# A change to a kernel

A Trainium2 kernel in raw Bass. Each change is traced through the code before it is run; then its result is given, and at the end why.

## The inputs

From the reference program:

~~~python
kernel_name = 'mk_decoder_postln_d4_seqx_r8_7c8a6e'
~~~

The reference program's inputs, by name, type and shape:

~~~text
x: float32 [32, 128, 128]
ctx_512: float32 [32, 77, 64]
L0_attn_Wq: float32 [128, 128]
L0_attn_Wk: float32 [128, 128]
L0_attn_Wv: float32 [128, 128]
L0_attn_Wo: float32 [128, 128]
L0_xattn_Wq: float32 [128, 128]
L0_xattn_bq: float32 [128]
L0_xattn_Wk: float32 [64, 128]
L0_xattn_bk: float32 [128]
L0_xattn_Wv: float32 [64, 128]
L0_xattn_bv: float32 [128]
L0_ffn_Wfc_s: float32 [128, 512]
L0_ffn_bfc_s: float32 [512]
L0_ffn_Wproj_s: float32 [512, 128]
L0_ffn_bproj_s: float32 [128]
L0_ffn_Wr: float32 [128, 8]
L0_ffn_Wfc: float32 [8, 128, 512]
L0_ffn_bfc: float32 [8, 512]
L0_ffn_Wproj: float32 [8, 512, 128]
L0_ffn_bproj: float32 [8, 128]
L1_attn_Wq: float32 [4, 128, 128]
L1_attn_Wk: float32 [4, 128, 128]
L1_attn_Wv: float32 [4, 128, 128]
L1_attn_Wo: float32 [4, 128, 128]
L1_attn_bo: float32 [4, 128]
L1_attn_ln1_g: float32 [4, 128]
L1_attn_ln1_b: float32 [4, 128]
L1_attn_W1: float32 [4, 128, 512]
L1_attn_b1: float32 [4, 512]
L1_attn_W2: float32 [4, 512, 128]
L1_attn_b2: float32 [4, 128]
L1_attn_ln2_g: float32 [4, 128]
L1_attn_ln2_b: float32 [4, 128]
L1_xattn_Wq: float32 [128, 128]
L1_xattn_Wkv: float32 [256, 64]
L1_xattn_Wo: float32 [128, 128]
L1_ffn_gate_w: float32 [8, 128]
L1_ffn_gate_b: float32 [8]
L1_ffn_w0: float32 [8, 256, 128]
L1_ffn_b0: float32 [8, 256]
L1_ffn_w1: float32 [8, 256, 128]
L1_ffn_b1: float32 [8, 256]
L1_ffn_w2: float32 [8, 128, 256]
L1_ffn_b2: float32 [8, 128]
L2_attn_Wq: float32 [128, 128]
L2_attn_bq: float32 [128]
L2_attn_Wk: float32 [128, 128]
L2_attn_bk: float32 [128]
L2_attn_Wv: float32 [128, 128]
L2_attn_bv: float32 [128]
L2_attn_Wo: float32 [128, 128]
L2_attn_bo: float32 [128]
L2_xattn_ln1_g: float32 [128]
L2_xattn_ln1_b: float32 [128]
L2_xattn_ln2_g: float32 [128]
L2_xattn_ln2_b: float32 [128]
L2_xattn_a1_wq: float32 [16, 128, 32]
L2_xattn_a1_wk: float32 [16, 128, 32]
L2_xattn_a1_wv: float32 [16, 128, 32]
L2_xattn_a1_li1_w: float32 [512, 128]
L2_xattn_a1_li1_b: float32 [128]
L2_xattn_a1_lnx_g: float32 [128]
L2_xattn_a1_lnx_b: float32 [128]
L2_xattn_a1_lny_g: float32 [128]
L2_xattn_a1_lny_b: float32 [128]
L2_xattn_a1_ln3_g: float32 [128]
L2_xattn_a1_ln3_b: float32 [128]
L2_xattn_a1_li2_w: float32 [128, 512]
L2_xattn_a1_li2_b: float32 [512]
L2_xattn_a1_li3_w: float32 [512, 128]
L2_xattn_a1_li3_b: float32 [128]
L2_xattn_a2_wq: float32 [16, 128, 32]
L2_xattn_a2_wk: float32 [16, 64, 32]
L2_xattn_a2_wv: float32 [16, 64, 32]
L2_xattn_a2_li1_w: float32 [512, 128]
L2_xattn_a2_li1_b: float32 [128]
L2_xattn_a2_lnx_g: float32 [128]
L2_xattn_a2_lnx_b: float32 [128]
L2_xattn_a2_lny_g: float32 [64]
L2_xattn_a2_lny_b: float32 [64]
L2_xattn_a2_ln3_g: float32 [128]
L2_xattn_a2_ln3_b: float32 [128]
L2_xattn_a2_li2_w: float32 [128, 512]
L2_xattn_a2_li2_b: float32 [512]
L2_xattn_a2_li3_w: float32 [512, 128]
L2_xattn_a2_li3_b: float32 [128]
L2_ffn_weight: float32 [128, 128]
L3_attn_W_q: float32 [128, 128]
L3_attn_b_q: float32 [128]
L3_attn_W_k: float32 [128, 128]
L3_attn_b_k: float32 [128]
L3_attn_W_v: float32 [128, 128]
L3_attn_b_v: float32 [128]
L3_attn_W_o: float32 [128, 128]
L3_attn_b_o: float32 [128]
L3_attn_rel_k_table: float32 [5, 8]
L3_attn_rel_v_table: float32 [5, 8]
L3_xattn_Wq: float32 [128, 128]
L3_xattn_bq: float32 [128]
L3_xattn_Wk: float32 [64, 128]
L3_xattn_bk: float32 [128]
L3_xattn_Wv: float32 [64, 128]
L3_xattn_bv: float32 [128]
L3_ffn_Wq: float32 [128, 128]
L3_ffn_Wk: float32 [128, 128]
L3_ffn_Wv: float32 [128, 128]
L3_ffn_Wo: float32 [128, 128]
L3_ffn_bo: float32 [128]
L3_ffn_Wr: float32 [128, 8]
L3_ffn_We1: float32 [8, 128, 512]
L3_ffn_be1: float32 [8, 512]
L3_ffn_We2: float32 [8, 512, 128]
L3_ffn_be2: float32 [8, 128]
L3_ffn_ln1_g: float32 [128]
L3_ffn_ln1_b: float32 [128]
L3_ffn_ln2_g: float32 [128]
L3_ffn_ln2_b: float32 [128]
~~~

## The kernel

This version passes the check below. Parts that the changes do not touch are left out, as marked.

~~~python
from contextlib import ExitStack
import concourse.bass as bass
from concourse import mybir
F32 = mybir.dt.float32
BF16 = mybir.dt.bfloat16
ALU = mybir.AluOpType
ACT = mybir.ActivationFunctionType
AX_X = mybir.AxisListType.X
P = 128
BATCH = 32
CTX_LEN, CTX_DIM = 77, 64
CHAINS = 2
PER = 4
GROUP = CHAINS * PER
TOK = PER * P
CTOK = PER * CTX_LEN
HEADS = 16
EXPERTS = 8
# ... lines 19 to 23 left out
def small_entries():
# ... lines 25 to 30 left out
    out += [("L0_ffn_Wr", EXPERTS), ("L0_ffn_b1", 4 * (EXPERTS + 1)), ("L0_ffn_b2", EXPERTS + 1)]
# ... lines 32 to 35 left out
    out += [("L1_ffn_Wr", EXPERTS), ("L1_ffn_br", EXPERTS), ("L1_ffn_b0", 2 * EXPERTS),
            ("L1_ffn_b1", 2 * EXPERTS), ("L1_ffn_b2", EXPERTS)]
# ... lines 38 to 47 left out
    out += [("L3_ffn_bo", 1), ("L3_ffn_Wr", EXPERTS), ("L3_ffn_b1", 4 * EXPERTS), ("L3_ffn_b2", EXPERTS),
            ("L3_ffn_ln1_g", 1), ("L3_ffn_ln1_b", 1), ("L3_ffn_ln2_g", 1), ("L3_ffn_ln2_b", 1)]
    out += [("rope_cos_q", 128), ("rope_sin_q", 128), ("rope_cos_k", 128), ("rope_sin_k", 128), ("head_pick", HEADS),
            ("mask8", 4), ("mask16", 2), ("gate_pick", EXPERTS), ("lin_block", 64),
            ("descending", EXPERTS)]
    return out
def pieces():
# ... lines 55 to 57 left out
    for e in range(EXPERTS + 1):
# ... lines 59 to 63 left out
    for e in range(EXPERTS):
# ... lines 65 to 68 left out
    for e in range(EXPERTS):
# ... lines 70 to 78 left out
def sequence():
# ... lines 80 to 102 left out
    e = moe("L0_ffn", "x", e, shared=True, act=ACT.Gelu_apprx_tanh, glu=False, on="logits")
# ... lines 104 to 116 left out
    e = moe("L1_ffn", "x", e, shared=False, act=ACT.Silu, glu=True, on="logits")
# ... lines 118 to 143 left out
    e = moe("L3_ffn_moe", "y", e, shared=False, act=ACT.Gelu, glu=False, on="probs")
# ... lines 145 to 149 left out
def segments(seq):
    out, norms, prev = [], [], None
    for st in seq:
        if st["kind"] == "norm":
            norms.append(st)
            continue
# ... lines 156 to 191 left out
    def made(self, label, key, by=1):
        self.counts[label] = self.counts.get(label, 0) + by
        assert (label, key) not in self.seen, (label, key)
        self.seen[(label, key)] = self.counts[label]
        return self.sem(label), by
    def have(self, label, key):
        assert not self.known or (label, key) in self.known, (label, key)
        return self.sem(label), self.known.get((label, key), 1)
# ... lines 200 to 205 left out
        before = self.tenant.get(i)
# ... lines 207 to 209 left out
    def where(self, tile):
        return self.place[tile]
def decoder(nc, io, known):
# ... lines 213 to 225 left out
    C = range(CHAINS)
    S = range(PER)
    items = [(c, s) for c in C for s in S]
    with ExitStack() as ctx:
        def sb(name, shape, dt=F32):
            return ctx.enter_context(nc.sbuf_tensor(name, shape, dt))
        psum = [ctx.enter_context(nc.psum_tensor(f"bank{i}", [P, 512], F32)) for i in range(8)]
        banks = Banks(psum, {"flow": range(8), "scores": (0, 1, 2, 3), "turned": (4, 5), "attend": (6,), "wide": (7,),
                             "head": (4, 5)})
        small = sb("small", [P, small_cols])
        slots = [sb(f"slot{i}", [P, slot_cols]) for i in range(SLOTS)]
        def W(name, rows=P):
            if name in small_at:
                o, n = small_at[name]
                return small[0:rows, o:o + n]
            slot, o, n = big_at[name]
            return slots[slot][0:rows, o:o + n]
# ... lines 243 to 260 left out
        B = {}
# ... lines 262 to 268 left out
        silu = [(B["hn"][c], B["hn2"][c]) for c in C]
# ... lines 270 to 280 left out
        probs = [work[:, i, 0:2048].rearrange("p (r j t) -> p r j t", r=4, j=4) for i in range(2)]
        probsT = [sb(f"probsT{i}", [P, 4, 4, P]) for i in range(2)]
        hid = [work[:, c, 0:4 * TOK].rearrange("p (m t) -> p m t", m=4) for c in C]
# ... lines 284 to 295 left out
        gate = [sb(f"gate{c}", [P, PER, EXPERTS]) for c in C]
        gpick = sb("gpick", [P, EXPERTS, P], BF16)
        gsplit = [sb(f"gsplit{c}", [P, PER, 3, EXPERTS], BF16) for c in C]
        grest = [sb(f"grest{c}", [P, 2, PER, EXPERTS]) for c in C]
        gateT = [sb(f"gateT{c}", [P, TOK], BF16) for c in C]
        gtmp = [sb(f"gtmp{c}", [P, 8, PER, EXPERTS]) for c in C]
        gcol = [sb(f"gcol{c}", [P, 8, PER]) for c in C]
# ... lines 303 to 312 left out
        with nc.Block() as block:
# ... lines 314 to 317 left out
            def _(pool):
# ... lines 319 to 323 left out
                def keep(t, op, fill, base, step, per_row):
                    return nc.gpsimd.affine_select(out=t[:], in_=t[:], compare_op=op, fill=fill, base=base,
# ... lines 326 to 331 left out
                for c in C:
# ... lines 333 to 336 left out
                    nc.gpsimd.memset(gateT[c][:], 0.0)
# ... lines 338 to 340 left out
            def _(dve):
# ... lines 342 to 356 left out
                nc.vector.tensor_copy(gpick[:], W("gate_pick").unsqueeze(2).to_broadcast([P, EXPERTS, P]))
# ... lines 358 to 394 left out
                    nc.tensor.matmul(psum[2][:, i:i + 1], center[:], W(name), start=True, stop=True)
                for i, n in enumerate(out_bias):
                    ins = nc.tensor.matmul(psum[1][:, i:i + 1], W(n + "_Wo"), const_v[:, i:i + 1], start=True, stop=True)
                ins.then_inc(setup_sum, 1)
        ev = Events(nc, ctx, known)
        made, have = ev.made, ev.have
        def input_of(after, c):
            label, name = after
            return have(label + (str(c) if label.endswith("_loaded") else ""), (name, c))
        def cols(ap, s):
            return ap[:, s * P:(s + 1) * P]
        def turned_by(st, r):
            return "turned_v" if st["post"] or r in VECTOR_TURNS else "turned_s"
        def blocks(st):
            return range(2 if st["D"] == 16 else 4)
        def masked_keys(st, c, j):
            rows, nk = 64 if st["D"] == 16 else P, st["nk"]
            keys = B["k"][c][0:rows, 0:PER * nk].rearrange("p (s t) -> p s t", s=PER)
            return km[c][0:rows, :, j, 0:nk], keys, W("mask16" if st["D"] == 16 else "mask8", rows)[:, j:j + 1]
        def output_step(c):
            return min((c + 1) * PER + 2, GROUP + 1)
        segs = segments(seq)
        def norm_rings(seg, c, i):
            if c == 0 and i == 0:
                return ("scores", "scores") if seg["prev"]["kind"] == "mha" else ("flow", "flow")
            if seg["stage"] and seg["stage"]["kind"] == "mha":
                return ("attend", "wide") if c else ("scores", "scores")
# ... lines 422 to 427 stand in the diff
            return "k_copy_v" if c else "k_copy"
        def per_block(st):
            return 2 if st["D"] == 16 else 4
        def weight(st, n):
            return W(f"{st['name']}_W{n}", CTX_DIM if st["kv"] and n in "kv" else P)
        with nc.Fori(0, BATCH // GROUP) as g:
            with nc.Block() as block:
                @block.tensor
                def _(pe):
                    def arrived(piece):
                        pe.wait_ge(*have(f"weights{slot_of[piece]}", piece))
                    def bank(tile, freed_by, kind="flow"):
                        b, before = banks.take(kind, tile, freed_by)
                        if before is not None:
                            pe.wait_ge(*have(*before))
                        return b
                    idle = [0]
                    def warm(n, ring="flow"):
                        idle[0] += 1
                        b = bank(("warm", idle[0]), None, ring)
                        for _ in range(n):
                            nc.tensor.matmul(b[:], identb[:], mask["causal"][:].unsqueeze(1).to_broadcast([P, 4, P]),
                                             start=True, stop=True)
                    def fill(b, n):
                        for _ in range(n):
                            nc.tensor.matmul(b[:], identb[:], mask["causal"][:].unsqueeze(1).to_broadcast([P, 4, P]),
                                             start=True, stop=True)
                    def waiting(c, i):
                        return (2 * i + 1 if c else i) if i else 3 if c else 0
                    def centre(st, c, ring, i):
# ... lines 458 to 460 left out
                        b = bank(("centred", n, c), ("normed", (n, c)), ring)
                        fill(b, waiting(c, i))
# ... lines 463 to 466 left out
                    def variance(st, c, ring, i):
                        n, rows, w = st["name"], st.get("rows", P), st.get("cols", TOK)
                        b = bank(("variance", n, c), ("log_var", (n, c)), ring)
                        if st["centred"]:
                            fill(b, waiting(c, i) + 1)
                        if n == "L2_ffn_ln" and c:
                            fill(b, 3)
# ... lines 474 to 477 left out
                    def rows_of(st, n, c, src, w, rows, nk, width, ring="flow"):
                        b = bank(("v_raw", n, c), ("v", (n, c)), ring)
# ... lines 480 to 483 left out
                    def mha_head(st, c):
                        n, nk, D = st["name"], st["nk"], st["D"]
                        ring = "head" if c else "scores"
                        if c == 0:
                            warm(5 if st["linear"] or st["rel"] else 4, "turned")
# ... lines 489 to 497 left out
                        if D == 32:
                            for t in range(4):
                                b = bank(("q_raw", n, c, t), ("q", (n, c, t)), ring)
                                nc.tensor.matmul(b[:, 0:TOK], W(n + "_wq")[:, t * P:(t + 1) * P], src[:],
                                                 start=True, stop=True).then_inc(*made("q_raw", (n, c, t)))
                                b = bank(("k_raw", n, c, t), (k_copied(c), (n, c, t)), ring)
                                nc.tensor.matmul(b[:, 0:PER * nk], W(n + "_wk", rows)[:, t * P:(t + 1) * P],
                                                 kv[:], start=True, stop=True).then_inc(*made("k_raw", (n, c, t)))
                                b = bank(("v_raw", n, c, t), ("v", (n, c, t)), "wide" if c else ring)
# ... lines 507 to 511 left out
                        for which in ("q", "qs", "k", "ks") if st["rope"] else ("q", "k"):
                            b = bank((which + "_raw", n, c),
# ... lines 514 to 519 left out
                        if st["rel"]:
                            b = bank(("vT_raw", n, c), ("vT", (n, c)), "attend" if c else ring)
                            nc.tensor.matmul(b[:, 0:TOK], weight(st, "v"), src[:],
                                             start=True, stop=True).then_inc(*made("vT_raw", (n, c)))
                        if st["linear"]:
                            b = bank(("lin_raw", n, c), ("lin_shift", (n, c)), "attend" if c else ring)
# ... lines 526 to 529 left out
                        if st["rel"]:
                            b = bank(("diag_raw", n, c), ("diag", (n, c)), "attend" if c else ring)
                            if c == 0:
                                warm(8, "turned")
# ... lines 534 to 541 left out
                    def mha(st, second, then):
                        n, nk, D = st["name"], st["nk"], st["D"]
                        J = per_block(st)
                        def global_heads(c):
                            b = bank(("lin_qT", n, c), ("lin_qTs", (n, c)), "head")
# ... lines 547 to 550 left out
                            b = bank(("lin_sum", n, c), ("lin_ctx", (n, c)), "head")
# ... lines 552 to 556 left out
                        def scores(t):
                            c, s = items[t]
                            if t < 2:
                                warm(4 if t else 7 if st["rope"] else 5 if st["linear"] else 6, "turned")
# ... lines 561 to 568 left out
                            for r0 in range(0, len(blocks(st)), 2):
                                pair = (r0, r0 + 1)
                                if t == 0 and r0:
                                    warm(8 if st["rel"] else 6, "turned")
                                for r in pair:
                                    b = bank(("scores", n, c, s, r), ("probs", (n, c, s, r)), "scores")
# ... lines 575 to 594 left out
                        def turn(t):
                            c, s = items[t]
                            for r in blocks(st):
                                if r == 0 and (st["linear"] or st["rel"]):
                                    warm(1 if st["linear"] and t >= 2 else 4, "wide")
                                if r and between:
                                    warm(between, "wide")
                                b = bank(("turned", n, c, s, r), (turned_by(st, r), (n, c, s, r)), "turned")
                                pe.wait_ge(*have("probs", (n, c, s, r)))
                                for j in range(J):
                                    ins = nc.tensor.transpose(b[0:nk, j * P:(j + 1) * P], probs[t % 2][:, r, j, 0:nk],
                                                              ident[:])
                                ins.then_inc(*made("turned", (n, c, s, r)))
                        def turn_spread(t):
                            c, s = items[t]
                            if st["linear"] and t in (0, PER - 1):
                                warm(4 if t else 8, "wide")
                            b = bank(("wide_turned", n, c, s), ("wide_taken", (n, c, s)), "wide")
# ... lines 613 to 617 left out
                        def attend(t):
                            c, s = items[t]
                            pr = probsT[t % 2]
                            b = bank(("attended", n, c, s), ("context", (n, c, s)), "attend")
                            if t == GROUP - 1:
                                fill(b, 1 if D == 32 else 3)
# ... lines 624 to 642 left out
                            if st["linear"]:
                                if s == 0:
                                    warm(3, "turned")
# ... lines 646 to 650 left out
                        def output(c):
                            if D == 32 and c == 0:
                                arrived(n + "_out")
                            b = bank(("proj", n, c), ("residual", (n, c)), "attend" if c else "turned")
# ... lines 655 to 685 left out
                    def xattn_head(st, c):
                        n = st["name"]
                        if c == 0:
                            warm(4)
                        pe.wait_ge(*input_of(st["after"], c))
                        pe.wait_ge(*input_of(("ctx_loaded", ""), c))
                        b = bank(("q_raw", n, c), ("q", (n, c)))
                        nc.tensor.matmul(b[:, 0:TOK], W(n + "_Wq"), B["x"][c][:], start=True,
                                         stop=True).then_inc(*made("q_raw", (n, c)))
                        b = bank(("k_raw", n, c), ("k", (n, c)))
# ... lines 696 to 699 left out
                    def xattn(st, second, then):
                        n = st["name"]
                        def scores(c):
                            b = bank(("xscores", n, c), ("xexp", (n, c)))
# ... lines 704 to 712 left out
                        for c in C:
                            warm(1 if c else 6)
                            b = bank(("xturned", n, c), ("xprobsT", (n, c)))
# ... lines 716 to 719 left out
                        for c in C:
                            if c == 0:
                                warm(1)
                            b = bank(("xout", n, c), ("residual", (n, c)))
# ... lines 724 to 729 left out
                    def mlp(st, second, then):
                        n = st["name"]
                        def up(c, m):
                            b = bank(("hid_raw", n, c, m), ("hid", (n, c, m)))
                            nc.tensor.matmul(b[:, 0:TOK], W(st["W1"])[:, m * P:(m + 1) * P], B[st["src"]][c][:],
                                             start=True, stop=True).then_inc(*made("hid_raw", (n, c, m)))
# ... lines 736 to 741 left out
                        warm(4)
# ... lines 743 to 745 left out
                        for c in C:
                            b = bank(("proj", n, c), ("acc_taken" if st["adds"] else "residual", (n, c)))
                            for m in range(4):
                                pe.wait_ge(*have("hid", (n, c, m)))
                                ins = nc.tensor.matmul(b[:, 0:TOK], W(st["W2"])[:, m * P:(m + 1) * P], hid[c][:, m, :],
# ... lines 751 to 755 left out
                    def moe_head(st, c):
                        n, base = st["name"], "L3_ffn" if st["name"] == "L3_ffn_moe" else st["name"]
                        if c == 0 and st["shared"]:
                            warm(3)
                        pe.wait_ge(*input_of(st["after"], c))
                        b = bank(("logits", n, c), ("logits_in", (n, c)))
                        for s in S:
                            out = b[:, s * EXPERTS:(s + 1) * EXPERTS]
                            ins = nc.tensor.matmul(out, cols(B[st["src"]][c], s), W(base + "_Wr"), start=True,
                                                   stop=True)
                        ins.then_inc(*made("logits", (n, c)))
                        yield
                    def moe(st, second, then):
                        n, base = st["name"], "L3_ffn" if st["name"] == "L3_ffn_moe" else st["name"]
                        work_items = [(e, c) for e in range(EXPERTS + st["shared"]) for c in C]
                        def up(e, c):
                            src = B[st["src"]][c][:]
                            if c == 0:
                                arrived(f"{n}_{e}")
                            if st["glu"]:
                                for m in range(2):
                                    for w, lab, by in (("w1", "gate_raw", "silu"), ("w0", "hid_raw", "gated")):
                                        b = bank((lab, n, e, c, m), (by, (n, e, c, m)))
                                        nc.tensor.matmul(b[:, 0:TOK], W(f"{base}_{w}_{e}")[:, m * P:(m + 1) * P], src,
                                                         start=True, stop=True).then_inc(*made(lab, (n, e, c, m)))
                                    if e == c == m == 0:
                                        step(second)
                                return
                            for m in range(4):
                                b = bank(("hid_raw", n, e, c, m), ("hid", (n, e, c, m)))
                                nc.tensor.matmul(b[:, 0:TOK], W(f"{base}_W1_{e}")[:, m * P:(m + 1) * P], src,
                                                 start=True, stop=True).then_inc(*made("hid_raw", (n, e, c, m)))
                                if e == c == 0 and m == 1:
                                    step(second)
                        def gate_rows(c):
                            b = bank(("gate_rows", n, c), ("gateT", (n, c)))[:].bitcast(BF16)
                            pe.wait_ge(*have("gate", (n, c)))
                            for s in S:
# ... lines 794 to 807 stand in the diff
                            for m in range(M):
                                pe.wait_ge(*have("gated" if st["glu"] else "hid", (n, e, c, m)))
                                ins = nc.tensor.matmul(b[:, 0:TOK], w[:, m * P:(m + 1) * P], hid[c][:, m, :],
                                                       start=(m == 0), stop=(m == M - 1))
                                if m == M - 1:
                                    ins.then_inc(*made("expert", (n, e, c)))
                                if last and m in (M // 2 - 1, M - 1):
                                    step(then)
                        for i in range(len(work_items) + 1):
                            if i < len(work_items):
                                up(*work_items[i])
                            if i == 0:
# ... lines 820 to 831 stand in the diff
                            if c:
                                drain(second)
                            else:
                                warm(4)
                            pe.wait_ge(*input_of(st["after"], c))
                            b = bank(("proj", st["name"], c), ("residual", (st["name"], c)))
                            nc.tensor.matmul(b[:, 0:TOK], tern[:], B["x"][c][:], start=True,
                                             stop=True).then_inc(*made("proj", (st["name"], c)))
                    heads = dict(mha=mha_head, xattn=xattn_head, moe=moe_head)
                    def front(seg, c):
                        for i, st in enumerate(seg["norms"]):
                            centred_in, variance_in = norm_rings(seg, c, i)
                            centre(st, c, centred_in, i)
                            yield
                            variance(st, c, variance_in, i)
                            yield
                        if not seg["norms"]:
                            yield
                            yield
                        if seg["stage"] and seg["stage"]["kind"] in heads:
                            yield from heads[seg["stage"]["kind"]](seg["stage"], c)
                    bodies = dict(mha=mha, xattn=xattn, mlp=mlp, moe=moe, linear=linear)
                    warm(40)
                    first = front(segs[0], 0)
                    for seg, after in zip(segs, segs[1:] + [None]):
                        second = front(seg, 1)
                        crossing(seg, first, second)
# ... lines 859 to 864 left out
                def _(act):
# ... lines 866 to 876 left out
                    def inverse_deviation(st, c):
# ... lines 878 to 885 left out
                        nc.scalar.activation(rs, rs, ACT.Exp, scale=-0.5).then_inc(*made("rstd", (n, c)))
                    def mha_head(st, c):
# ... lines 888 to 903 left out
                        for j in range(0, J, 2):
                            out, keys, sel = masked_keys(st, c, j)
                            nc.scalar.activation(out, keys, ACT.Copy, scale=sel).then_inc(*made("k_masked_s", (n, c, j)))
# ... lines 907 to 925 left out
                    def mha(st, second, then):
                        n, nk, D = st["name"], st["nk"], st["D"]
                        J = per_block(st)
                        def soften(t):
# ... lines 930 to 934 left out
                            for r in blocks(st):
# ... lines 936 to 938 left out
                                for j in range(J):
                                    out = probs[t % 2][:, r, j, 0:nk]
# ... lines 941 to 947 left out
                                ins.then_inc(*made("probs", (n, c, s, r)))
                        def untangle(t):
                            c, s = items[t]
                            for r in blocks(st):
                                if turned_by(st, r) != "turned_s":
                                    continue
# ... lines 954 to 1000 left out
                            ins.then_inc(*made("xexp", (n, c)))
                        for c in C:
                            act.wait_ge(*have("xturned", (n, c)))
                            nc.scalar.activation(pxT[c][0:CTX_LEN], banks.where(("xturned", n, c))[0:CTX_LEN, 0:TOK]
                                                 .rearrange("p (s f) -> p s f", s=PER),
                                                 ACT.Copy).then_inc(*made("xprobsT", (n, c)))
                    def mlp(st, second, then):
                        n = st["name"]
                        drain(second)
                        tables(special[ACT.Gelu])
                        for c in C:
                            for m in range(4):
                                act.wait_ge(*have("hid_raw", (n, c, m)))
                                nc.scalar.activation(hid[c][:, m, :], banks.where(("hid_raw", n, c, m))[:, 0:TOK], ACT.Gelu,
                                                     bias=W(st["b1"])[:, m:m + 1]).then_inc(*made("hid", (n, c, m)))
                        tables(common)
                        step(then)
                        step(then)
                    def moe_head(st, c):
                        n = st["name"]
                        if st["on"] == "probs":
                            act.wait_ge(*have("logits_in", (n, c)))
                            nc.scalar.activation(gtmp[c][:, 0], gtmp[c][:, 0], ACT.Exp).then_inc(*made("router_exp", (n, c)))
                        yield
                    def moe(st, second, then):
                        n, base = st["name"], "L3_ffn" if st["name"] == "L3_ffn_moe" else st["name"]
                        drain(second)
# ... lines 1028 to 1038 stand in the diff
                                    for m in range(2):
                                        act.wait_ge(*have("gate_raw", (n, e, c, m)))
                                        if e:
                                            act.wait_ge(*have("gated", (n, e - 1, c, m)))
                                        nc.scalar.activation(silu[c][m][:], banks.where(("gate_raw", n, e, c, m))[:, 0:TOK],
                                                             st["act"], bias=W(base + "_b1")[:, 2 * e + m:2 * e + m + 1]
                                                             ).then_inc(*made("silu", (n, e, c, m)))
                                else:
                                    for m in range(4):
                                        act.wait_ge(*have("hid_raw", (n, e, c, m)))
# ... lines 1049 to 1061 stand in the diff
                                nc.scalar.activation(gb[c][:], banks.where(("gate_wide", n, e, c))[:, 0:TOK],
                                                     ACT.Copy).then_inc(*made("gate_copy", (n, e, c)))
                        step(then)
                    def linear(st, second, then):
                        drain(second)
                    heads = dict(mha=mha_head, xattn=xattn_head, moe=moe_head)
                    def front(seg, c):
                        for st in seg["norms"]:
                            square(st, c)
                            yield
                            inverse_deviation(st, c)
                            yield
                        if not seg["norms"]:
                            yield
                            yield
                        if seg["stage"] and seg["stage"]["kind"] in heads:
                            yield from heads[seg["stage"]["kind"]](seg["stage"], c)
                    bodies = dict(mha=mha, xattn=xattn, mlp=mlp, moe=moe, linear=linear)
                    tables(common)
                    first = front(segs[0], 0)
                    for seg, after in zip(segs, segs[1:] + [None]):
                        second = front(seg, 1)
                        crossing(seg, first, second)
                        if after is None:
                            drain(second)
                            break
                        first = front(after, 0)
                        bodies[seg["stage"]["kind"]](seg["stage"], second, first)
                @block.vector
                def _(dve):
# ... lines 1092 to 1115 left out
                            V.scalar_tensor_tensor(dst, dst, shift, B[st["add"]][c][:], ALU.add,
                                                   ALU.add).then_inc(*made("normed", (n, c)))
                        else:
                            V.tensor_scalar(dst, dst, shift, None, ALU.add).then_inc(*made("normed", (n, c)))
                    def mha_head(st, c):
# ... lines 1121 to 1123 left out
                        scale = float(D) ** -0.5
                        if D == 32:
                            for t in range(4):
                                dve.wait_ge(*have("q_raw", (n, c, t)))
                                V.tensor_scalar(q4[c][:, t, :], banks.where(("q_raw", n, c, t))[:, 0:TOK], scale, None,
# ... lines 1129 to 1149 left out
                        else:
                            for a in "qk":
# ... lines 1152 to 1155 left out
                                if a == "q" and st["bias"]:
                                    V.tensor_scalar(out, raw, W(f"{n}_bq"), scale, ALU.add, ALU.mult).then_inc(*made(a, (n, c)))
                                elif a == "q":
                                    V.tensor_scalar(out, raw, scale, None, ALU.mult).then_inc(*made(a, (n, c)))
# ... lines 1160 to 1202 left out
                    def mha(st, second, then):
# ... lines 1204 to 1226 left out
                        def row_max(t):
                            c, s = items[t]
                            m = rowmax[t % 2]
                            if t >= 2:
                                dve.wait_ge(*have("probs", (n, *items[t - 2], blocks(st)[-1])))
# ... lines 1232 to 1245 left out
                        def invert(t):
                            c, s = items[t]
                            total, inv, out = expsum[t % 2], inverse[t % 2], spread[t % 2]
                            dve.wait_ge(*have("probs", (n, c, s, blocks(st)[-1])))
# ... lines 1250 to 1276 left out
                        def untangle(t):
                            c, s = items[t]
                            for r in blocks(st):
                                if turned_by(st, r) != "turned_v":
                                    continue
# ... lines 1282 to 1374 left out
                    def mlp(st, second, then):
                        n = st["name"]
                        drain(second)
                        for c in C:
# ... lines 1379 to 1381 left out
                            if not st["adds"]:
                                V.scalar_tensor_tensor(dst, b, W(st["b2"]), B[st["res"]][c][:], ALU.add, ALU.add
                                                       ).then_inc(*made("residual", (n, c)))
                                continue
                            V.scalar_tensor_tensor(part[c][:], b, W(st["b2"]), B[st["res"]][c][:], ALU.add, ALU.add
                                                   ).then_inc(*made("acc_taken", (n, c)))
                            dve.wait_ge(*have("acc_taken", (n, c)))
                            if len(st["adds"]) == 2:
                                link(V.tensor_tensor(part[c][:], part[c][:], B[st["adds"][1]][c][:], ALU.add))
                            V.tensor_tensor(dst, part[c][:], B[st["adds"][0]][c][:], ALU.add).then_inc(*made("residual", (n, c)))
                        step(then)
                        step(then)
                    wide = [P, PER, EXPERTS]
                    def bc(col):
                        return col.unsqueeze(2).to_broadcast(wide)
                    def moe_head(st, c):
                        n, base = st["name"], "L3_ffn" if st["name"] == "L3_ffn_moe" else st["name"]
                        T = [gtmp[c][:, i] for i in range(8)]
                        k = [gcol[c][:, i] for i in range(8)]
                        raw = banks.where(("logits", n, c))[:, 0:PER * EXPERTS].rearrange("p (s e) -> p s e", s=PER)
                        dve.wait_ge(*have("logits", (n, c)))
                        if st["on"] == "probs":
                            link(V.tensor_reduce(k[6], raw, AX_X, ALU.max))
                            V.tensor_tensor(T[0], raw, bc(k[6]), ALU.subtract).then_inc(*made("logits_in", (n, c)))
                        else:
                            if st["glu"]:
                                br = W(base + "_br").unsqueeze(1).to_broadcast(wide)
                                V.tensor_tensor(T[0], raw, br, ALU.add).then_inc(*made("logits_in", (n, c)))
                            else:
                                V.tensor_copy(T[0], raw).then_inc(*made("logits_in", (n, c)))
                            dve.wait_ge(*have("logits_in", (n, c)))
                        yield
# ... lines 1414 to 1419 stand in the diff
                            T = [gtmp[c][:, i] for i in range(8)]
                            k = [gcol[c][:, i] for i in range(8)]
                            if st["on"] == "probs":
                                dve.wait_ge(*have("router_exp", (n, c)))
# ... lines 1424 to 1429 stand in the diff
                                link(V.tensor_tensor(T[2], v, bc(k[2 * i]), ALU.is_ge))
                                link(V.tensor_tensor(T[2], T[2], desc, ALU.mult))
                                link(V.tensor_reduce(k[2 * i + 1], T[2], AX_X, ALU.max))
                                link(V.tensor_tensor(T[3 + i], T[2], bc(k[2 * i + 1]), ALU.is_equal))
                                if i == 0:
                                    link(V.scalar_tensor_tensor(T[5], T[3], MASKED, T[0], ALU.mult, ALU.add))
                                    v = T[5]
                            V.tensor_tensor(k[6], k[0], k[2], ALU.subtract).then_inc(*made("gate_gap", (n, c)))
                        for c in C:
                            T = [gtmp[c][:, i] for i in range(8)]
                            k = [gcol[c][:, i] for i in range(8)]
                            dve.wait_ge(*have("gate_tanh", (n, c)))
                            V.tensor_scalar(k[4], k[6], 0.5, 0.5, ALU.mult, ALU.add)
                            link(V.tensor_scalar(k[5], k[6], -0.5, 0.5, ALU.mult, ALU.add))
                            V.tensor_tensor(T[6], T[3], bc(k[4]), ALU.mult)
                            link(V.tensor_tensor(T[7], T[4], bc(k[5]), ALU.mult))
                            link(V.tensor_tensor(gate[c][:], T[6], T[7], ALU.add))
                            for i in range(3):
                                left = grest[c][:, i - 1] if i else gate[c][:]
                                ins = V.tensor_copy(gsplit[c][:, :, i], left)
                                if i < 2:
# ... lines 1451 to 1465 stand in the diff
                            u, src = B["u"][c][:], B[st["src"]][c][:]
                            dve.wait_ge(*have("expert", (n, e, c)))
                            if st["shared"] and e == 0:
                                V.scalar_tensor_tensor(u, b, bias, src, ALU.add, ALU.add).then_inc(*made("expert_taken", (n, e, c)))
                                return
                            dve.wait_ge(*have("gate_copy", (n, e, c)))
                            V.scalar_tensor_tensor(part[c][:], b, bias, gb[c][:], ALU.add, ALU.mult
                                                   ).then_inc(*made("expert_taken", (n, e, c)))
                            dve.wait_ge(*have("expert_taken", (n, e, c)))
                            if e == E - 1:
                                V.tensor_tensor(u, u, part[c][:], ALU.add).then_inc(*made("residual", (n, c)))
# ... lines 1477 to 1490 stand in the diff
                    def linear(st, second, then):
                        for c in C:
                            if c:
                                drain(second)
                            dve.wait_ge(*have("proj", (st["name"], c)))
                            V.tensor_tensor(B["u"][c][:], banks.where(("proj", st["name"], c))[:, 0:TOK], B["x"][c][:], ALU.add
                                            ).then_inc(*made("residual", (st["name"], c)))
                    heads = dict(mha=mha_head, xattn=xattn_head, moe=moe_head)
                    def front(seg, c):
                        for st in seg["norms"]:
                            yield
                            apply(st, c)
                            yield
                        if not seg["norms"]:
                            yield
                            yield
                        if seg["stage"] and seg["stage"]["kind"] in heads:
                            yield from heads[seg["stage"]["kind"]](seg["stage"], c)
                    bodies = dict(mha=mha, xattn=xattn, mlp=mlp, moe=moe, linear=linear)
                    first = front(segs[0], 0)
                    for seg, after in zip(segs, segs[1:] + [None]):
                        second = front(seg, 1)
                        crossing(seg, first, second)
                        if after is None:
                            drain(second)
                            break
                        first = front(after, 0)
                        bodies[seg["stage"]["kind"]](seg["stage"], second, first)
                @block.gpsimd
                def _(pool):
# ... lines 1521 to 1525 left out
                    def mha(st):
                        n = st["name"]
                        if summed_by_pool(st, 0):
                            for t, (c, s) in enumerate(items):
                                last = POOL_SUMS[-1]
                                pool.wait_ge(*have("probs", (n, c, s, last)))
# ... lines 1532 to 1536 left out
                                values, nk = probs[t % 2][:, 0:last + 1, :, :], st["nk"]
# ... lines 1538 to 1596 left out
def lay_out(i):
# ... lines 1598 to 1623 left out
    for e in range(EXPERTS + 1):
# ... lines 1625 to 1640 left out
    for e in range(EXPERTS):
# ... lines 1642 to 1660 left out
    for e in range(EXPERTS):
        p[f"L3_ffn_W1_{e}"], p[f"L3_ffn_W2_{e}"] = i["L3_ffn_We1"][e], deep(i["L3_ffn_We2"][e])
    return p
def shape_constants():
    import numpy as np
    D = P // HEADS
# ... lines 1667 to 1670 left out
    scale = float(D) ** -0.5
    k = {"rope_cos_k": np.cos(theta), "rope_sin_k": np.sin(theta) * sign}
    k |= {"rope_cos_q": k["rope_cos_k"] * scale, "rope_sin_q": k["rope_sin_k"] * scale}
# ... lines 1674 to 1677 left out
    k["gate_pick"] = (f[:, None] % EXPERTS == np.arange(EXPERTS)[None]) & (f[:, None] < 3 * EXPERTS)
    k["lin_block"] = (g[:, None] // 16 == g[None] // 16)
    k["descending"] = np.tile(np.arange(EXPERTS, 0, -1)[None], (P, 1))
# ... lines 1681 to 1703 left out
~~~

## The check

Each version is built for the chip and then run in the instruction-level simulator with its race detector on. The run must end, and the outputs must be finite and agree with the reference within bounds. A version can fail by a data race, a semaphore race, a deadlock, NaN or inf, wrong values, a read of memory that it has not written, or a refusal by the build. The simulator fills memory that was never written with NaN and refuses most reads of bytes that still belong to an earlier tile.

## Change 1, to the kernel above

~~~diff
--- before.py
+++ after.py
@@ -422,6 +422,11 @@
             return "flow", "flow"
         def summed_by_pool(st, r):
             return not st["linear"] and not st["mask"] and r in POOL_SUMS
+        def gates_at(st, i):
+            work_items = [(e, c) for e in range(EXPERTS + st["shared"]) for c in C]
+            if st["shared"]:
+                return work_items[i - 1:i] if i > 2 else []
+            return work_items[0:2] if i == 2 else work_items[i - 1:i] if i > 2 else []
         def per_feature(st):
             return 4 if st["D"] == 32 else 3 if st["rel"] else 1
         def k_copied(c):
@@ -794,14 +799,14 @@
                                 ins = nc.tensor.transpose(b[0:3 * EXPERTS, s * P:(s + 1) * P],
                                                           gsplit[c][:, s].rearrange("p i e -> p (i e)"), identb[:])
                             ins.then_inc(*made("gate_rows", (n, c)))
+                        def spread_gate(e, c):
+                            b = bank(("gate_wide", n, e, c), ("gate_copy", (n, e, c)))
+                            if e == st["shared"]:
+                                pe.wait_ge(*have("gateT", (n, c)))
+                            nc.tensor.matmul(b[:, 0:TOK], gpick[:, e - st["shared"]], gateT[c][:], start=True,
+                                             stop=True).then_inc(*made("gate_wide", (n, e, c)))
                         def down(e, c):
                             last = (e, c) == work_items[-1]
-                            if not (st["shared"] and e == 0):
-                                b = bank(("gate_wide", n, e, c), ("gate_copy", (n, e, c)))
-                                if e == st["shared"]:
-                                    pe.wait_ge(*have("gateT", (n, c)))
-                                nc.tensor.matmul(b[:, 0:TOK], gpick[:, e - st["shared"]], gateT[c][:], start=True,
-                                                 stop=True).then_inc(*made("gate_wide", (n, e, c)))
                             M = 2 if st["glu"] else 4
                             b = bank(("expert", n, e, c), ("expert_taken", (n, e, c)))
                             w = W(f"{base}_w2_{e}" if st["glu"] else f"{base}_W2_{e}")
@@ -820,12 +825,20 @@
                                 warm(7 if st["on"] == "probs" else 4)
                                 drain(second)
                             if i == 1:
+                                warm(2)
+                                down(*work_items[0])
+                            if i == 2:
+                                if st["shared"]:
+                                    down(*work_items[1])
                                 warm(6 if st["on"] == "probs" else 3)
                                 for c in C:
                                     gate_rows(c)
-                                if st["glu"]:
-                                    warm(29)
-                            if i:
+                                if not st["shared"]:
+                                    for c in C:
+                                        spread_gate(0, c)
+                                    down(*work_items[1])
+                            if i > 2:
+                                spread_gate(*work_items[i - 1])
                                 down(*work_items[i - 1])
                     def linear(st, second, then):
                         for c in C:
@@ -1028,11 +1041,6 @@
                         tables(special[st["act"]])
                         work_items = [(e, c) for e in range(EXPERTS + st["shared"]) for c in C]
                         for i in range(len(work_items) + 1):
-                            if i == 1:
-                                for c in C:
-                                    act.wait_ge(*have("gate_gap", (n, c)))
-                                    nc.scalar.activation(gcol[c][:, 6], gcol[c][:, 6], ACT.Tanh, scale=0.5
-                                                         ).then_inc(*made("gate_tanh", (n, c)))
                             if i < len(work_items):
                                 e, c = work_items[i]
                                 if st["glu"]:
@@ -1049,13 +1057,15 @@
                                         nc.scalar.activation(hid[c][:, m, :], banks.where(("hid_raw", n, e, c, m))[:, 0:TOK],
                                                              st["act"], bias=W(base + "_b1")[:, 4 * e + m:4 * e + m + 1]
                                                              ).then_inc(*made("hid", (n, e, c, m)))
+                            if i == 1:
+                                for c in C:
+                                    act.wait_ge(*have("gate_gap", (n, c)))
+                                    nc.scalar.activation(gcol[c][:, 6], gcol[c][:, 6], ACT.Tanh, scale=0.5
+                                                         ).then_inc(*made("gate_tanh", (n, c)))
                             if i == len(work_items):
                                 tables(common)
                                 step(then)
-                            if i:
-                                e, c = work_items[i - 1]
-                                if st["shared"] and e == 0:
-                                    continue
+                            for e, c in gates_at(st, i):
                                 act.wait_ge(*have("gate_wide", (n, e, c)))
                                 if e - st["shared"] > 0:
                                     act.wait_ge(*have("expert_taken", (n, e - 1, c)))
@@ -1414,6 +1424,15 @@
                     def moe(st, second, then):
                         n, base = st["name"], "L3_ffn" if st["name"] == "L3_ffn_moe" else st["name"]
                         desc = W("descending").unsqueeze(1).to_broadcast(wide)
+                        E = EXPERTS + st["shared"]
+                        work_items = [(e, c) for e in range(E) for c in C]
+                        def gated(e, c):
+                            for m in range(2):
+                                b = banks.where(("hid_raw", n, e, c, m))[:, 0:TOK]
+                                dve.wait_ge(*have("silu", (n, e, c, m)))
+                                dve.wait_ge(*have("hid_raw", (n, e, c, m)))
+                                V.scalar_tensor_tensor(hid[c][:, m, :], b, W(base + "_b0")[:, 2 * e + m:2 * e + m + 1],
+                                                       silu[c][m][:], ALU.add, ALU.mult).then_inc(*made("gated", (n, e, c, m)))
                         for c in C:
                             if c:
                                 drain(second)
@@ -1424,6 +1443,8 @@
                                 link(V.tensor_reduce(k[6], T[0], AX_X, ALU.add))
                                 link(V.reciprocal(k[7], k[6]))
                                 link(V.tensor_tensor(T[0], T[0], bc(k[7]), ALU.mult))
+                            if c and st["glu"]:
+                                gated(0, 0)
                             v = T[0]
                             for i in range(2):
                                 link(V.tensor_reduce(k[2 * i], v, AX_X, ALU.max))
@@ -1451,15 +1472,6 @@
                                     link(ins)
                                     link(V.tensor_tensor(grest[c][:, i], left, gsplit[c][:, :, i], ALU.subtract))
                             ins.then_inc(*made("gate", (n, c)))
-                        E = EXPERTS + st["shared"]
-                        work_items = [(e, c) for e in range(E) for c in C]
-                        def gated(e, c):
-                            for m in range(2):
-                                b = banks.where(("hid_raw", n, e, c, m))[:, 0:TOK]
-                                dve.wait_ge(*have("silu", (n, e, c, m)))
-                                dve.wait_ge(*have("hid_raw", (n, e, c, m)))
-                                V.scalar_tensor_tensor(hid[c][:, m, :], b, W(base + "_b0")[:, 2 * e + m:2 * e + m + 1],
-                                                       silu[c][m][:], ALU.add, ALU.mult).then_inc(*made("gated", (n, e, c, m)))
                         def combine(e, c):
                             b = banks.where(("expert", n, e, c))[:, 0:TOK]
                             bias = W(base + "_b2")[:, e:e + 1]
@@ -1477,14 +1489,16 @@
                             else:
                                 link(V.tensor_tensor(u, src if e == 0 else u, part[c][:], ALU.add))
                         for i in range(len(work_items) + 1):
-                            if i < len(work_items) and st["glu"]:
+                            if 0 < i < len(work_items) and st["glu"]:
                                 gated(*work_items[i])
-                            if i == 1:
+                            if i == 2:
                                 for c in C:
                                     dve.wait_ge(*have("gate_rows", (n, c)))
                                     V.tensor_copy(gateT[c][0:3 * EXPERTS], banks.where(("gate_rows", n, c))[:].bitcast(BF16)
                                                   [0:3 * EXPERTS, 0:TOK]).then_inc(*made("gateT", (n, c)))
-                            if i:
+                            for e, c in gates_at(st, i):
+                                combine(e, c)
+                            if st["shared"] and i in (1, 2):
                                 combine(*work_items[i - 1])
                         step(then)
                         step(then)
~~~

### Trace

1. Hunks in the diff's order.
 - `gates_at(st, i)` is new: the list of gated items that ACT copies and DVE combines at trip `i`.
 - PE: `spread_gate` is cut out of `down`. It touches `gate_wide` tiles on the flow ring, `gpick` and `gateT`.
 - PE loop: `down` of item 0 moves to `i == 1` after `warm(2)`. At `i == 2` come `gate_rows`, and for unshared stages both expert-0 spreads and `down` of item 1. `warm(29)` goes.
 - ACT: the Tanh moves behind trip 1's activations, and the gate copies loop over `gates_at`.
 - DVE: `gated` and `work_items` move up. `gated(0, 0)` sits inside the router loop at c = 1, and the main loop skips it at i = 0.
 - DVE loop: `gateT` moves to i = 2, and combines follow `gates_at`, plus the shared expert at i = 1 and 2.

2. Item coverage. Shared L0 has 9 experts and 18 items. `gates_at` is empty for i = 0, 1, 2, gives `items[2] = (1, 0)` at i = 3, and `items[17] = (8, 1)` at i = 18. The shared combines are items 0 and 1 at i = 1 and 2. PE spreads from i = 3, so the lists agree. Unshared L1 and L3 have 16 items: (0,0) and (0,1) at i = 2, `items[2]` at i = 3, `items[15]` at i = 16. PE spreads (0,0), (0,1) at i = 2 and `items[i - 1]` afterwards. Every `gate_wide`, `gate_copy` and `expert_taken` is made once, in the same item order as before, so label counts keep their meaning.

3. `gateT` before its first read. In L0, DVE writes it at i = 2 after `gate_rows`; PE reads it at i = 3 in `spread_gate(1, 0)`, with `e == st["shared"]`, so `pe.wait_ge(*have("gateT", (n, c)))` is issued. In L1, e = 0 equals `shared` = 0, so the wait is issued there too. Closed.

4. Router against Tanh. ACT in trip 1 first does the activations of item (0,1), then waits `gate_gap`. Could the router block those? `hid_raw(0, 1)` comes from PE's `up` at i = 1, and PE's earlier `drain(second)` needs of DVE at most its c = 1 `drain`, which precedes any `gate_tanh` wait. For L1, `gated(0, 0)` needs `silu` and `hid_raw` of (0,0), both from trip 0. The second DVE router loop, which waits `gate_tanh`, starts only after `gate_gap` of both chains. No cycle here.

5. `hid[0]` reuse in L1. DVE's `gated(1, 0)` at i = 2 now runs before `combine(0, 0)`, whose wait on `expert` formerly came first. Can it overwrite `hid[0][:, m, :]` while `down(0, 0)` reads it? `gated` waits `hid_raw (1, 0, m)`. PE issues `up(1, 0)` at i = 2, after `down(0, 0)` at i = 1, and the Trainium skill's TensorE page states that MATMULs start and complete in program order. The completed `hid_raw(1, 0)` therefore implies that `down(0, 0)` is finished. Closed. The same holds for (1,1): `up(1, 1)` at i = 3 follows `down(0, 1)` at i = 2. `silu[c][m]` reuse has `act.wait_ge(*have("gated", (n, e - 1, c, m)))`.

6. Bank tenancy in L0. `"flow": range(8)` has eight banks. `bank` takes one and, when `before is not None`, waits for the previous tenant's freeing event. Most of `take`'s body is left out; what prints is a tenant per index and a ring per kind. Taken in rotation, with `expert(0,0)` as number 0:
 - `up(1, 0)` takes 1 to 4, `expert(0,1)` 5, `warm` 6, `gate_rows` 7 and 8.
 - Number 8 is the bank of `expert(0,0)`, freed by `expert_taken(0,0)`. DVE makes it at i = 1 from the branch `if st["shared"] and e == 0`, which needs only `expert`. It does not need `gate_rows`.
 - Then `up(1, 1)` takes 9 to 12, and `gate_wide(1,0)` takes 13, the bank of `expert(0,1)` (5). That is freed by DVE's shared combine at i = 2, after `gateT`, whose `gate_rows` are already issued.
 L0 therefore gets through this stretch.

7. Bank tenancy in L1, the same count from `expert(0,0)`, taken by `down(*work_items[0])` at i = 1:
 - number 0: `expert(0,0)`, freed by `expert_taken (0,0)`;
 - i = 2, `up(1, 0)` with `glu`: `gate_raw` m0, `hid_raw` m0, `gate_raw` m1, `hid_raw` m1 are 1 to 4. `step(second)` is only under `e == c == m == 0`, so nothing is interleaved;
 - `warm(6 if st["on"] == "probs" else 3)`: one take, number 5, since `warm` calls `bank` once and repeats the matmul in it;
 - `gate_rows(0)` and `gate_rows(1)`: 6 and 7;
 - `spread_gate(0, 0)`: `bank(("gate_wide", n, e, c), ...)` is number 8, which is bank 0 again.
 All nine takes are on the flow ring and consecutive, so the starting index does not matter.

8. Does anything free `expert(0,0)` before that take? PE stops on `expert_taken (0,0)`. On DVE, at i = 2, `gated(1, 0)` and the `gateT` copies go through, then `combine(0, 0)` runs. With `shared` false it skips the early return and reaches `dve.wait_ge(*have("gate_copy", (n, e, c)))` before the `scalar_tensor_tensor` that increments `expert_taken`. On ACT, at i = 2, `gates_at` gives (0,0), and `act.wait_ge(*have("gate_wide", (n, e, c)))` precedes the copy that increments `gate_copy`. `gate_wide (0,0)` is incremented by the very matmul that PE has not issued. The chain is PE on `expert_taken`, DVE on `gate_copy`, ACT on `gate_wide`, back to PE: a closed cycle, independent of timing. The semaphores cannot rescue it: (0,0) is the first `expert_taken` of this stage, so no other increment of the stage can stand in.

9. Why did the earlier form not close this way? There `gate_wide(e, c)` was taken just before `expert(e, c)` in `down`, so the gate spread never had to wait for its own expert's bank. The new order places `expert(0,0)` a full ring ahead of its gate. L1's `gate_wide(0,1)` is number 9, behind the blocked one on PE.

10. L3_ffn_moe, unshared and without `glu`: `up(1, 0)` takes four `hid_raw`, then `warm`, two `gate_rows`, and `gate_wide(0,0)` is again number 8. The same cycle waits there, but L1 comes first.

11. Other places. The new PE operands are the moved ones: `gpick` and `gateT` in SBUF, a PSUM output of TOK = 512 fp32 columns, one bank. `gb[c]` reuse keeps the `expert_taken (e - 1)` wait. No new buffer is added. The moved `gated` reads `B`-independent tiles and `W(base + "_b0")`, present for L1 and called only under `glu`.

12. Forecast. The data orderings in steps 3 and 5 hold, and L0 should finish its stage. L1 then meets the three-engine cycle of step 8, on every schedule, provided that the eight-bank ring rotates, which the printed `range(8)` and tenant lookup suggest but the left-out lines of `take` do not show. The run should stop with PE, DVE and ACT waiting on each other.

Verdict before the run: it deadlocks (chance of passing: 6 in 100).

### Result

The version deadlocked.

~~~text
DeadlockException: Deadlock detected!
simulate(): machine quiescent with 9 timeline(s) still parked — deadlock:
  Core 0: DVE waits for ACT, ACT waits for PE, PE waits for DVE.
  The program has branches, so an instruction said to be still to come may never run.
  Core 0: DVE is stuck at I-12464 (TensorScalarPtr, kernel.py:1484): gate_copy (Sem118) is 16 and must be >= 17. ACT I-7978 (Activation, kernel.py:1072) adds 1 on each pass of its loop, and ACT is stuck in that loop at I-8962; 47 more instructions would add to it.
  Core 0: ACT is stuck at I-8962 (Activation, kernel.py:1072): gate_wide (Sem123) is 16 and must be >= 17. PE I-972 (Matmult, kernel.py:806) adds 1 on each pass of its loop, and PE is stuck in that loop at I-3523; 47 more instructions would add to it.
  Core 0: PE is stuck at I-3523 (EventSemaphore, just before kernel.py:806): expert_taken (Sem115) is 18 and must be >= 19. DVE I-11027 (TensorScalarPtr, kernel.py:1481) adds 1 on each pass of its loop, and DVE is stuck in that loop at I-12464; 49 more instructions would add to it.
  Core 0: SP is stuck at I-14916 (DMACopy, kernel.py:1589): expert (Sem114) is 19 and must be >= 20. PE I-929 (Matmult, kernel.py:815) adds 1 on each pass of its loop, and PE is stuck in that loop at I-3523; 49 more instructions would add to it.
  Core 0: PL is stuck at I-14468 (Ev
~~~

## Trying a fix

Steps 7 and 8 found this fault. The message's `gate_copy` 16 of 17, `gate_wide` 16 of 17 and `expert_taken` 18 of 19 are L1's first ones, after L0's 16 and 18. A repair can put one fewer flow take between `expert(0,0)` and `gate_wide(0,0)`; step 10's L3 needs one too.

~~~diff
--- before.py
+++ after.py
@@ -794,5 +794,8 @@
                                     step(second)
                         def gate_rows(c):
-                            b = bank(("gate_rows", n, c), ("gateT", (n, c)))[:].bitcast(BF16)
+                            b = bank(("gate_rows", n, c), ("gateT", (n, c)))
+                            if c == 0 and not st["shared"]:
+                                fill(b, 6 if st["on"] == "probs" else 3)
+                            b = b[:].bitcast(BF16)
                             pe.wait_ge(*have("gate", (n, c)))
                             for s in S:
@@ -831,5 +834,5 @@
                                 if st["shared"]:
                                     down(*work_items[1])
-                                warm(6 if st["on"] == "probs" else 3)
+                                    warm(6 if st["on"] == "probs" else 3)
                                 for c in C:
                                     gate_rows(c)
~~~

In L1 and L3 the filler matmuls go into the bank of `gate_rows(0)`, so `gate_wide(0,0)` is take 7, the bank of `warm(2)`. Take 8, `gate_wide(0,1)`, waits for `expert_taken(0,0)`, whose gate is then already issued. Later takes wait only for work issued earlier. L0 stays as it ran. The ring shifts by one after L1, which restores the original phase there. A race in the reordered stages, hidden so far, is the main remaining risk. Chance of passing: 86 in 100.

The patched version passed the check.

The run confirms the cure in the simulator, with L1 and L3 both past their first gates (the patched version was not run on a chip). The cycle is gone and no wait was added. The filler matmuls stay; their separate bank is given up in L1 and L3, while L0 keeps `warm`. There is no take to spare before `gate_wide(0,0)`: it is take 7, and take 8 lands on the bank of `expert(0,0)`. The printed code shows no other place to mend.

## Why change 1 failed

The rule comes from the code: `bank` waits for the previous tenant's freeing event, so a tile may not take a bank whose release needs that same tile, or anything else that PE issues only after the take. Before the change, `down` took `gate_wide(e, c)` directly before `expert(e, c)`, so a gate's spread was always issued before the bank that depended on it was taken. The waits are program semaphores, so a chip would hang too (not run); the Trainium skill's page on debugging hangs lists unsatisfiable waits as a cause.

The trace in hindsight. Steps 7 and 8 decided it. SP's `expert` at 19 confirms that `expert(0,0)` was issued.

Step 11 is false in "reads `B`-independent tiles": `silu = [(B["hn"][c], B["hn2"][c]) for c in C]`. The read still follows the `silu` wait. Step 1 is false in "`down` of item 0 moves to `i == 1`": the old `if i:` already ran it in that trip, and what moved to trip 2 on PE is `gate_rows`, the `warm` before it and the spread of (0,0).

Steps 6 and 7 rested on the left-out body of `take`; PE's stop on `expert_taken` bears out the eight-bank rotation. Step 10's second cycle in L3 was never reached by the failing version; by the same count the patched version removes it.

To carry over. When a tile's take is moved later than the tile whose release depends on it, count the takes between them on the ring, `warm` included. If the later take, or any take before it, lands on the earlier tile's bank, check whether that bank's release needs work that the engine issues only after the take that waits.
